# A change to a kernel

A Trainium2 kernel in raw Bass. Each change is traced through the code before it is run; then its result is given, and at the end why.

## The inputs

From the reference program:

~~~python
kernel_name = 'mk_xattn_ffn_d1_seqx_r8_6cfca1'
~~~

The reference program's inputs, by name, type and shape:

~~~text
x: float32 [16, 128, 256]
ctx_2048: float32 [16, 128, 256]
L0_xattn_gamma: float32 []
L0_ffn_Wg: float32 [2, 256]
L0_ffn_W0a: float32 [512, 256]
L0_ffn_b0a: float32 [512]
L0_ffn_W0b: float32 [256, 512]
L0_ffn_b0b: float32 [256]
L0_ffn_W1a: float32 [512, 256]
L0_ffn_b1a: float32 [512]
L0_ffn_W1b: float32 [256, 512]
L0_ffn_b1b: float32 [256]
~~~

## The kernel

This version passes the check below.

~~~python
from contextlib import ExitStack
import concourse.bass as bass
from concourse import mybir
F32 = mybir.dt.float32
BF16 = mybir.dt.bfloat16
ACT = mybir.ActivationFunctionType
ALU = mybir.AluOpType
AX = mybir.AxisListType
B, C, L = 16, 128, 256
HEADS = 8
DH = C // HEADS
LC = L // 128
EXPERTS = 2
HID = 2 * L
HM = HID // 128
UNITS = EXPERTS * HM
PAIR = 2
TOK = PAIR * C
SLOTS = 4
EPS = 1e-5
SCALE = float(DH) ** -0.5
Q_PARTS = (0, 0, 0, 1, 1, 2)
K_PARTS = (0, 1, 2, 0, 1, 0)
STACK = DH * len(Q_PARTS)
ROWS = STACK + 2
STACK_INC = 16 * len(Q_PARTS)
ORDER = (0, 2, 4, 6, 1, 3, 5, 7)
STEPS = B // PAIR
LOOPS = (STEPS - 2) // 2
LAST_C = 5
LD_INC = 4 * 16
def count(i, c, per=1, plus=0):
    return i * (SLOTS * per) + (c * per + plus)
def rounds(i, c, per):
    return i * per + (c // SLOTS + 1) * per
def at_least(i, c, n):
    return c >= n
def prepares(i, c):
    return not isinstance(i, int) or c + 2 < B
def has_next(i, c):
    return not isinstance(i, int) or c + 1 < B
def build(nc, x, ctx, vt_pad, w1, w2, b1, b2, wg, gamma, out):
    with ExitStack() as stack:
        def sb(name, shape, dt=F32):
            return stack.enter_context(nc.sbuf_tensor(name, shape, dt))
        def pb(name, shape, dt=F32):
            return stack.enter_context(nc.psum_tensor(name, shape, dt))
        def sem(name):
            return stack.enter_context(nc.semaphore(name))
        xt = sb("xt", [128, SLOTS, L])
        qk = sb("qk", [128, SLOTS, 2, L])
        vt = sb("vt", [128, SLOTS, LC, HEADS, 32])
        w1t = sb("w1t", [128, LC, EXPERTS, HID])
        w2t = sb("w2t", [128, UNITS, L])
        b1t = sb("b1t", [128, UNITS])
        wgb = sb("wgb", [128, EXPERTS, L])
        gam = sb("gam", [128, 1])
        identf = sb("identf", [128, 128])
        identb = sb("identb", [128, 128], BF16)
        half = sb("half", [128, 2, 32])
        onesb = sb("onesb", [128, 128], BF16)
        power = sb("power", [128, 1])
        bias_f = sb("bias_f", [128, EXPERTS * L])
        bias_r = sb("bias_r", [128, EXPERTS * L])
        bias_p = sb("bias_p", [128, 3, EXPERTS * L], BF16)
        bias_rows = sb("bias_rows", [128, EXPERTS * L], BF16)
        mv1 = sb("mv1", [128, 2, 16])
        mv2 = sb("mv2", [128, 2, 16])
        rest = sb("rest", [128, 2, L])
        parts = sb("parts", [128, 2, 2, 3, L], BF16)
        qkst = sb("qkst", [128, SLOTS, HEADS, 2, L], BF16)
        nmax = sb("nmax", [128, 2, LC, HEADS])
        mparts = sb("mparts", [128, 2, LC, 2, HEADS], BF16)
        mrow = sb("mrow", [2 * HEADS, 2, L], BF16)
        P = sb("P", [128, 2, HEADS, LC, L])
        psum_l = sb("psum_l", [128, 2, HEADS, L])
        rden = sb("rden", [128, L])
        att = sb("att", [128, L])
        x1 = sb("x1", [128, SLOTS, L])
        xn = sb("xn", [128, 2, L])
        gate_prod = sb("gate_prod", [128, 2, L])
        logit = sb("logit", [128, SLOTS, EXPERTS])
        mask = sb("mask", [128, SLOTS, EXPERTS])
        xnT = sb("xnT", [128, 2, LC, TOK])
        hid = sb("hid", [128, 2, UNITS, TOK])
        yt = sb("yt", [128, 2, L])
        y = sb("y", [128, 2, L])
        smax = [pb(f"smax{n}", [128, LC, L]) for n in range(2)]
        st = [pb(f"st{n}", [128, LC, L]) for n in range(2)]
        od = pb("od", [128, 2, L])
        ff = [pb(f"ff{n}", [128, 2, TOK]) for n in range(2)]
        tr = pb("tr", [128, 512])
        tr_x = tr[:, 0:LC * 128].rearrange("p (a t) -> p a t", a=LC)
        tr_m = tr[0:2 * HEADS, 256:384].bitcast(BF16)
        s_ld = [sem(f"s_ld{n}") for n in range(SLOTS)]
        s_w = sem("s_w")
        s_small = sem("s_small")
        s_stk = [sem(f"s_stk{n}") for n in range(SLOTS)]
        s_mst = [sem(f"s_mst{n}") for n in range(SLOTS)]
        s_st = [sem(f"s_st{n}") for n in range(2)]
        s_const = sem("s_const")
        s_ones = sem("s_ones")
        s_bias = sem("s_bias")
        s_stat1, s_aggr1, s_var1, s_rstd1, s_qn = map(sem, ("s_stat1", "s_aggr1", "s_var1", "s_rstd1", "s_qn"))
        s_hi, s_rest, s_mid, s_rest2, s_lo = map(sem, ("s_hi", "s_rest", "s_mid", "s_rest2", "s_lo"))
        s_smax = sem("s_smax")
        s_max = sem("s_max")
        s_mhi, s_mmid = sem("s_mhi"), sem("s_mmid")
        s_mT = sem("s_mT")
        s_mrow = sem("s_mrow")
        s_sc = sem("s_sc")
        s_exp = sem("s_exp")
        s_add = sem("s_add")
        s_pv = sem("s_pv")
        s_rden, s_att, s_x1 = sem("s_rden"), sem("s_att"), sem("s_x1")
        s_stat2, s_aggr2, s_var2, s_rstd2, s_xn = map(sem, ("s_stat2", "s_aggr2", "s_var2", "s_rstd2", "s_xn"))
        s_logit = sem("s_logit")
        s_mask = sem("s_mask")
        s_xT, s_xTc = sem("s_xT"), sem("s_xTc")
        s_g1 = sem("s_g1")
        s_hid = sem("s_hid")
        s_g2 = sem("s_g2")
        s_y0, s_y = sem("s_y0"), sem("s_y")
        block = stack.enter_context(nc.Block())
        def steps(eng, step, tail):
            step(0, 0, first=True)
            with eng.Fori(0, LOOPS) as i:
                step(i, 2)
                step(i, 4)
            step(0, 2 * (STEPS - 1), last=True)
            tail()
        def half_steps(eng, start, rest, tail):
            rest(0, 0, ffn=False)
            start(0, 1)
            rest(0, 1, ffn=False)
            start(0, 2)
            with eng.Fori(0, LOOPS) as i:
                for c in (2, 3, 4, 5):
                    rest(i, c)
                    start(i, c + 1)
            rest(0, 14)
            start(0, 15)
            rest(0, 15)
            tail()
        @block.sync
        def _(sp):
            def slot_free(i, c):
                if not (c < SLOTS and isinstance(i, int)):
                    sp.wait_ge(s_x1, count(i, c, 1, -3))
            def load(i, c):
                s = c % SLOTS
                b = count(i, c)
                sp.dma_start(xt[:, s, :], x[b]).then_inc(s_ld[s], 16)
                for n, src in enumerate((x, ctx)):
                    sp.dma_start(qk[:, s, n, :], src[b].rearrange("(h d) l -> d h l", d=DH)).then_inc(s_ld[s], 16)
                sp.dma_start(vt[:, s, :, :, :].rearrange("p a h d -> p (a h d)"), vt_pad[b]).then_inc(s_ld[s], 16)
            def stacks(i, c, early=False):
                s = c % SLOTS
                six = parts[:, c % 2, :, :, :].rearrange("p n a l -> p (n a) l")
                order = list(enumerate(zip(Q_PARTS, K_PARTS)))
                if early:
                    order.sort(key=lambda entry: max(entry[1]))
                else:
                    sp.wait_ge(s_lo, count(i, c, 1, 1))
                for r, (qp, kp) in order:
                    if early:
                        sp.wait_ge((s_hi, s_mid, s_lo)[max(qp, kp)], count(i, c, 1, 1))
                    sp.dma_start(qkst[DH * r:DH * (r + 1), s, :, :, :],
                                 six[:, qp:kp + 4:kp + 3 - qp, :]).then_inc(s_stk[s], 16)
            def max_rows(i, c):
                sp.wait_ge(s_mrow, count(i, c, 1, 1))
                sp.dma_start(qkst[STACK:ROWS, c % SLOTS, :, 0, :], mrow[:, c % 2, :]).then_inc(s_mst[c % SLOTS], 16)
            def store(i, c):
                sp.wait_ge(s_y, count(i, c, 1, 1))
                sp.wait_ge(s_small, 64)
                sp.dma_start(out[count(i, c)], y[:, c % 2, :]).then_inc(s_st[c % 2], 16)
            def phase(i, c, last=False, ffn=True):
                n_left = B - c if last else SLOTS
                ends = c == LAST_C and not isinstance(i, int)
                if n_left > 3:
                    if ends:
                        sp.wait_ge(s_small, 64)
                    slot_free(i, c + 3)
                    if ends:
                        with sp.If(i < LOOPS - 1):
                            load(nc.s_assert_within(i, 0, LOOPS - 2), c + 3)
                    else:
                        load(i, c + 3)
                if n_left > 1 and c % 2 == 0:
                    max_rows(i, c + 1)
                if n_left > 2:
                    stacks(i, c + 2)
                if n_left > 1 and c % 2:
                    max_rows(i, c + 1)
                if c % 2 and ffn:
                    store(i, c - 3)
                    store(i, c - 2)
            load(0, 0)
            load(0, 1)
            sp.dma_start(bias_f[:, :], b2.partition_broadcast(128)).then_inc(s_small, 16)
            sp.dma_start(gam[:, :], gamma.partition_broadcast(128)).then_inc(s_small, 16)
            sp.dma_start(wgb[:, :, :].rearrange("p a c -> p (a c)"), wg.partition_broadcast(128)).then_inc(s_small, 16)
            sp.dma_start(b1t[:, :], b1).then_inc(s_small, 16)
            stacks(0, 0, early=True)
            stacks(0, 1, early=True)
            load(0, 2)
            max_rows(0, 0)
            sp.dma_start(w1t[:, :, :, :].rearrange("p a e f -> p (a e f)"), w1).then_inc(s_w, 16)
            sp.dma_start(w2t[:, :, :].rearrange("p u l -> p (u l)"), w2).then_inc(s_w, 16)
            def step(i, c, first=False, last=False):
                phase(i, c, last, not first)
                phase(i, c + 1, last, not first)
            def tail():
                store(0, B - 2)
                store(0, B - 1)
                for n in range(2):
                    sp.wait_ge(s_st[n], 16 * (B // 2 + 1))
            steps(sp, step, tail)
        @block.gpsimd
        def _(pool):
            pool.memset(identf[:, :], 0.0).then_inc(s_const, 1)
            pool.memset(power[:, :], -0.5).then_inc(s_const, 1)
            pool.memset(half[:, :, :], 0.0).then_inc(s_const, 1)
            pool.wait_ge(s_const, 3)
            pool.affine_select(out=identf[:, :], in_=identf[:, :], compare_op=ALU.not_equal, fill=1.0,
                               base=0, pattern=[[-1, 128]], channel_multiplier=1).then_inc(s_const, 1)
            for e in range(2):
                pool.memset(half[:, e, 16 * e:16 * e + 16], 1.0).then_inc(s_const, 1)
            pool.wait_ge(s_const, 6)
            pool.tensor_copy(identb[:, :], identf[:, :]).then_inc(s_const, 1)
            def rstd(i, c, mv, s_var, s_rstd):
                pool.wait_ge(s_var, count(i, c, 1, 1))
                pool.tensor_tensor(mv[:, c % 2, 11:12], mv[:, c % 2, 10:11], power[:, :], ALU.pow).then_inc(s_rstd, 1)
            def rest1(i, c):
                if not (c < 1 and isinstance(i, int)):
                    pool.wait_ge(s_lo, count(i, c))
                pool.wait_ge(s_hi, count(i, c, 1, 1))
                pool.tensor_tensor(rest[:, :, :], qk[:, c % SLOTS, :, :], parts[:, c % 2, :, 0, :],
                                   ALU.subtract).then_inc(s_rest, 1)
            def rest2(i, c):
                pool.wait_ge(s_mid, count(i, c, 1, 1))
                pool.tensor_tensor(parts[:, c % 2, :, 2, :], rest[:, :, :], parts[:, c % 2, :, 1, :],
                                   ALU.subtract).then_inc(s_lo, 1)
            def add(i, c, k):
                h = ORDER[k]
                pool.wait_ge(s_exp, count(i, c, HEADS, k + 1))
                pool.tensor_tensor(psum_l[:, c % 2, h, :], P[:, c % 2, h, 0, :], P[:, c % 2, h, 1, :],
                                   ALU.add).then_inc(s_add, 1)
            for c in range(2):
                rstd(0, c, mv1, s_var1, s_rstd1)
            rest1(0, 1)
            rest2(0, 1)
            def phase(i, c, last=False):
                prep = not last or c + 2 < B
                if not (c < 2 and isinstance(i, int)):
                    pool.wait_ge(s_pv, count(i, c, 1, -1))
                even = c % 2 == 0
                for k in range(HEADS):
                    add(i, c, k)
                    if even and k == 2 and c:
                        rstd(i, c - 1, mv2, s_var2, s_rstd2)
                    if k == 0 and prep:
                        rstd(i, c + 2, mv1, s_var1, s_rstd1)
                    if k == 2 and not even:
                        rstd(i, c - 1, mv2, s_var2, s_rstd2)
                    if k == (5 if even else 2) and prep:
                        rest1(i, c + 2)
                    if k == (7 if even else 3) and prep:
                        rest2(i, c + 2)
            def step(i, c, first=False, last=False):
                phase(i, c, last)
                phase(i, c + 1, last)
            steps(pool, step, lambda: rstd(0, B - 1, mv2, s_var2, s_rstd2))
        @block.vector
        def _(dve):
            for n in range(2):
                dve.sem_inc(s_st[n], 16)
            dve.memset(onesb[:, :], 1.0).then_inc(s_ones, 1)
            dve.memset(bias_rows[:, :], 0.0).then_inc(s_ones, 1)
            def stats(i, c, src, mv, s_stat):
                dve.bn_stats(mv[:, c % 2, 0:6], src).then_inc(s_stat, 1)
            def aggregate(i, c, mv, s_stat, s_aggr):
                dve.wait_ge(s_stat, count(i, c, 1, 1))
                dve.memset(mv[:, c % 2, 12:13], 0.0)
                dve.bn_aggr(mv[:, c % 2, 8:10], mv[:, c % 2, 0:6]).then_inc(s_aggr, 1)
            def add_eps(i, c, mv, s_aggr, s_var):
                dve.wait_ge(s_aggr, count(i, c, 1, 1))
                dve.tensor_scalar_add(mv[:, c % 2, 10:11], mv[:, c % 2, 9:10], EPS).then_inc(s_var, 1)
            def stats1(i, c):
                s = c % SLOTS
                dve.wait_ge(s_ld[s], rounds(i, c, LD_INC))
                stats(i, c, qk[:, s, 0, :], mv1, s_stat1)
            def normalise(i, c, dst, src, mv, s_rstd, s_done):
                m = mv[:, c % 2, :]
                dve.wait_ge(s_rstd, count(i, c, 1, 1))
                dve.tensor_scalar(dst, src, m[:, 8:9], m[:, 11:12], ALU.subtract, ALU.mult).then_inc(s_done, 1)
            def moments1(i, c):
                stats1(i, c)
                aggregate(i, c, mv1, s_stat1, s_aggr1)
                add_eps(i, c, mv1, s_aggr1, s_var1)
            def q_norm(i, c):
                s = c % SLOTS
                normalise(i, c, qk[:, s, 0, :], qk[:, s, 0, :], mv1, s_rstd1, s_qn)
            def take_max(i, c, k):
                dve.wait_ge(s_smax, count(i, c, HEADS, k + 1))
                dve.tensor_reduce(nmax[:, c % 2, :, ORDER[k]], smax[k % 2][:, :, :], AX.X, ALU.max,
                                  negate=True).then_inc(s_max, 1)
            def split_max(i, c):
                dve.wait_ge(s_max, count(i, c + 1, HEADS))
                dve.tensor_copy(mparts[:, c % 2, :, 0, :], nmax[:, c % 2, :, :]).then_inc(s_mhi, 1)
                dve.wait_ge(s_mhi, count(i, c, 1, 1))
                dve.tensor_tensor(mparts[:, c % 2, :, 1, :], nmax[:, c % 2, :, :], mparts[:, c % 2, :, 0, :],
                                  ALU.subtract).then_inc(s_mmid, 1)
            def post_recip(i, c):
                dve.wait_ge(s_pv, count(i, c, 1, 1))
                dve.reciprocal(rden[:, :], od[:, 1, :]).then_inc(s_rden, 1)
            def post_scale(i, c):
                dve.wait_ge(s_rden, count(i, c, 1, 1))
                dve.scalar_tensor_tensor(out=att[:, :], in0=od[:, 0, :], scalar=gam[:, 0:1], in1=rden[:, :],
                                         op0=ALU.mult, op1=ALU.mult).then_inc(s_att, 1)
            def post_add(i, c):
                dve.wait_ge(s_att, count(i, c, 1, 1))
                dve.tensor_tensor(x1[:, c % SLOTS, :], att[:, :], xt[:, c % SLOTS, :], ALU.add).then_inc(s_x1, 1)
            def stats2(i, c):
                dve.wait_ge(s_x1, count(i, c, 1, 1))
                stats(i, c, x1[:, c % SLOTS, :], mv2, s_stat2)
            def x_norm(i, c):
                normalise(i, c, xn[:, c % 2, :], x1[:, c % SLOTS, :], mv2, s_rstd2, s_xn)
            def gate(i, c):
                s = c % SLOTS
                dve.wait_ge(s_xn, count(i, c, 1, 1))
                if not (c < 1 and isinstance(i, int)):
                    dve.wait_ge(s_logit, count(i, c, 2))
                for e in range(EXPERTS):
                    dve.tensor_tensor_reduce(out=gate_prod[:, e, :], in0=xn[:, c % 2, :], in1=wgb[:, e, :],
                                             scale=1.0, scalar=0.0, op0=ALU.mult, op1=ALU.add,
                                             accum_out=logit[:, s, e:e + 1]).then_inc(s_logit, 1)
                dve.wait_ge(s_logit, count(i, c, 2, 2))
                for e, op in enumerate((ALU.is_ge, ALU.is_lt)):
                    dve.tensor_tensor(mask[:, s, e:e + 1], logit[:, s, 0:1], logit[:, s, 1:2], op).then_inc(s_mask, 1)
            def final_0(i, c):
                s, t = c % SLOTS, c % 2
                dve.wait_ge(s_g2, count(i, c, 1, 1))
                dve.wait_ge(s_mask, count(i, c, 2, 2))
                dve.scalar_tensor_tensor(out=yt[:, t, :], in0=ff[t][:, 0, :], scalar=mask[:, s, 0:1],
                                         in1=x1[:, s, :], op0=ALU.mult, op1=ALU.add).then_inc(s_y0, 1)
            def final_1(i, c):
                s, t = c % SLOTS, c % 2
                dve.wait_ge(s_y0, count(i, c, 1, 1))
                dve.wait_ge(s_st[t], i * (SLOTS // 2 * 16) + (c // 2 + 1) * 16)
                dve.scalar_tensor_tensor(out=y[:, t, :], in0=ff[t][:, 1, :], scalar=mask[:, s, 1:2],
                                         in1=yt[:, t, :], op0=ALU.mult, op1=ALU.add).then_inc(s_y, 1)
            def final(i, c):
                final_0(i, c)
                final_1(i, c)
            for c in range(2):
                moments1(0, c)
            q_norm(0, 0)
            dve.wait_ge(s_qn, 1)
            dve.tensor_copy(parts[:, 0, :, 0, :], qk[:, 0, :, :]).then_inc(s_hi, 1)
            q_norm(0, 1)
            dve.wait_ge(s_hi, 1)
            dve.tensor_tensor(rest[:, :, :], qk[:, 0, :, :], parts[:, 0, :, 0, :], ALU.subtract).then_inc(s_rest, 1)
            dve.wait_ge(s_rest, 1)
            dve.tensor_copy(parts[:, 0, :, 1, :], rest[:, :, :]).then_inc(s_mid, 1)
            dve.wait_ge(s_mid, 1)
            dve.tensor_tensor(parts[:, 0, :, 2, :], rest[:, :, :], parts[:, 0, :, 1, :], ALU.subtract).then_inc(s_lo, 1)
            for n in range(SLOTS):
                dve.memset(qkst[STACK:ROWS, n, :, 1, :], 1.0).then_inc(s_ones, 1)
            dve.wait_ge(s_small, 64)
            dve.tensor_copy(bias_p[:, 0, :], bias_f[:, :]).then_inc(s_bias, 1)
            dve.wait_ge(s_bias, 1)
            dve.tensor_tensor(bias_r[:, :], bias_f[:, :], bias_p[:, 0, :], ALU.subtract).then_inc(s_bias, 1)
            dve.wait_ge(s_bias, 2)
            dve.tensor_copy(bias_p[:, 1, :], bias_r[:, :]).then_inc(s_bias, 1)
            dve.wait_ge(s_bias, 3)
            dve.tensor_tensor(bias_p[:, 2, :], bias_r[:, :], bias_p[:, 1, :], ALU.subtract).then_inc(s_bias, 1)
            dve.wait_ge(s_bias, 4)
            dve.wait_ge(s_ones, 2 + SLOTS)
            for n in range(3):
                dve.tensor_copy(bias_rows[32 * n:32 * n + 1, :], bias_p[32 * n:32 * n + 1, n, :]).then_inc(s_bias, 1)
            for k in range(HEADS):
                take_max(0, 0, k)
            split_max(0, 0)
            moments1(0, 2)
            for k in range(4):
                take_max(0, 1, k)
            def start(i, c):
                if c % 2 == 0:
                    post_recip(i, c - 1)
                    if c < B:
                        take_max(i, c + 1, 0)
                    post_scale(i, c - 1)
                    if c < B:
                        take_max(i, c + 1, 1)
                    post_add(i, c - 1)
                    if c < B:
                        take_max(i, c + 1, 2)
                    stats2(i, c - 1)
                    aggregate(i, c - 1, mv2, s_stat2, s_aggr2)
                    add_eps(i, c - 1, mv2, s_aggr2, s_var2)
                    if c >= 4:
                        final_0(i, c - 3)
                    if c < B:
                        take_max(i, c + 1, 3)
                    if c >= 4:
                        final_1(i, c - 3)
            def rest_of(i, c, ffn=True):
                def maxima(*heads):
                    if has_next(i, c):
                        for k in heads:
                            take_max(i, c + 1, k)
                prep = prepares(i, c)
                if c % 2:
                    post_recip(i, c - 1)
                    if prep:
                        stats1(i, c + 2)
                    post_scale(i, c - 1)
                    if prep:
                        aggregate(i, c + 2, mv1, s_stat1, s_aggr1)
                    post_add(i, c - 1)
                    if prep:
                        add_eps(i, c + 2, mv1, s_aggr1, s_var1)
                    maxima(0)
                    stats2(i, c - 1)
                    maxima(1)
                    aggregate(i, c - 1, mv2, s_stat2, s_aggr2)
                    if prep:
                        q_norm(i, c + 2)
                    add_eps(i, c - 1, mv2, s_aggr2, s_var2)
                    maxima(2, 3)
                    x_norm(i, c - 1)
                    maxima(4, 5, 6, 7)
                else:
                    if c:
                        x_norm(i, c - 1)
                    if prep:
                        q_norm(i, c + 2)
                    maxima(4, 5, 6, 7)
                if has_next(i, c):
                    split_max(i, c + 1)
                if c % 2:
                    if isinstance(i, int):
                        if c + 3 < B:
                            moments1(i, c + 3)
                    elif c < LAST_C:
                        moments1(i, c + 3)
                    else:
                        with dve.If(i < LOOPS - 1):
                            moments1(nc.s_assert_within(i, 0, LOOPS - 2), c + 3)
                if c:
                    gate(i, c - 1)
                if ffn and c % 2:
                    final(i, c - 3)
            def tail():
                start(0, B)
                x_norm(0, B - 1)
                gate(0, B - 1)
                final(0, B - 2)
                final(0, B - 1)
            half_steps(dve, start, rest_of, tail)
        @block.scalar
        def _(act):
            def copy_hi(i, c):
                s = c % SLOTS
                act.wait_ge(s_ld[s], rounds(i, c, LD_INC))
                act.wait_ge(s_qn, count(i, c, 1, 1))
                if not (c < 2 and isinstance(i, int)):
                    act.wait_ge(s_stk[s ^ 2], rounds(i, c - 2, STACK_INC))
                act.activation(parts[:, c % 2, :, 0, :], qk[:, s, :, :], ACT.Copy).then_inc(s_hi, 1)
            def copy_mid(i, c):
                act.wait_ge(s_rest, count(i, c, 1, 1))
                act.activation(parts[:, c % 2, :, 1, :], rest[:, :, :], ACT.Copy).then_inc(s_mid, 1)
            def exp(i, c, k):
                act.wait_ge(s_sc, count(i, c, HEADS, k + 1))
                act.activation(P[:, c % 2, ORDER[k], :, :], st[k % 2][:, :, :], ACT.Exp,
                               scale=SCALE).then_inc(s_exp, 1)
            def copy_max_rows(i, c):
                if not (c < 2 and isinstance(i, int)):
                    act.wait_ge(s_mst[(c - 2) % SLOTS], rounds(i, c - 2, 16))
                act.wait_ge(s_mT, count(i, c, 1, 1))
                act.activation(mrow[:, c % 2, :], tr_m, ACT.Copy).then_inc(s_mrow, 1)
            def copy_xT(i, c):
                t = c % 2
                act.wait_ge(s_xT, count(i, c, 1, 1))
                act.activation(xnT[:, c // 2 % 2, :, t * C:(t + 1) * C], tr_x, ACT.Copy).then_inc(s_xTc, 1)
            def hidden(i, c, u):
                if u % 2 == 0:
                    act.wait_ge(s_g1, count(i, c, UNITS // 4, u // 2 + 1))
                act.activation(hid[:, c // 2 % 2, u, :], ff[u // 2 % 2][:, u % 2, :],
                               ACT.Gelu if u < HM else ACT.Relu, bias=b1t[:, u:u + 1]).then_inc(s_hid, 1)
            act.wait_ge(s_hi, 1)
            copy_hi(0, 1)
            copy_mid(0, 1)
            copy_max_rows(0, 0)
            act.wait_ge(s_small, 64)
            def phase(i, c, last=False, ffn=True):
                n_left = B - c if last else SLOTS
                before = not (c < 1 and isinstance(i, int))
                if not (c < 2 and isinstance(i, int)):
                    act.wait_ge(s_pv, count(i, c, 1, -1))
                for k in range(HEADS):
                    exp(i, c, k)
                    if k == (4 if c % 2 == 0 else 2) and n_left > 2:
                        copy_hi(i, c + 2)
                    if k == (6 if c % 2 == 0 else 4) and before:
                        copy_xT(i, c - 1)
                    if k == (7 if c % 2 == 0 else 3) and n_left > 2:
                        copy_mid(i, c + 2)
                    if k == 6 and n_left > 1 and c % 2:
                        copy_max_rows(i, c + 1)
                    if ffn and c % 2 and k in (1, 3):
                        hidden(i, c - 3, k + 3)
                        hidden(i, c - 3, k + 4)
                if c % 2 == 0:
                    if n_left > 1:
                        copy_max_rows(i, c + 1)
                    for u in range(HM):
                        if ffn:
                            hidden(i, c - 2, u)
            def step(i, c, first=False, last=False):
                phase(i, c, last, not first)
                phase(i, c + 1, last, not first)
            def tail():
                copy_xT(0, B - 1)
                for u in range(UNITS):
                    hidden(0, B - 2, u)
            steps(act, step, tail)
        @block.tensor
        def _(pe):
            def scores_for_max(i, c, k):
                s, h = c % SLOTS, ORDER[k]
                if k == 0:
                    pe.wait_ge(s_stk[s], rounds(i, c, STACK_INC))
                if not (c < 1 and k < 2 and isinstance(i, int)):
                    pe.wait_ge(s_max, count(i, c, HEADS, k - 1))
                for a in range(LC):
                    mm = pe.matmul(smax[k % 2][:, a, :], qkst[0:STACK, s, h, 0, a * 128:(a + 1) * 128],
                                   qkst[0:STACK, s, h, 1, :], start=True, stop=True)
                mm.then_inc(s_smax, 1)
            def scores(i, c, k):
                s, h = c % SLOTS, ORDER[k]
                if k == 0:
                    pe.wait_ge(s_mst[s], rounds(i, c, 16))
                if not (c < 1 and k < 2 and isinstance(i, int)):
                    pe.wait_ge(s_exp, count(i, c, HEADS, k - 1))
                for a in range(LC):
                    mm = pe.matmul(st[k % 2][:, a, :], qkst[0:ROWS, s, h, 1, a * 128:(a + 1) * 128],
                                   qkst[0:ROWS, s, h, 0, :], start=True, stop=True)
                mm.then_inc(s_sc, 1)
            def values(i, c, g):
                s, heads = c % SLOTS, ORDER[4 * g:4 * g + 4]
                pe.wait_ge(s_exp, count(i, c, HEADS, 4 * g + 4))
                if g == 0:
                    pe.wait_ge(s_ld[s], rounds(i, c, LD_INC))
                    if not (c < 1 and isinstance(i, int)):
                        pe.wait_ge(s_att, count(i, c))
                for a in range(LC):
                    for j, h in enumerate(heads):
                        pe.matmul(od[32 * j:32 * j + 32, 0, :], vt[:, s, a, h, :], P[:, c % 2, h, a, :],
                                  start=g == 0 and a == 0, stop=False)
            def sums(i, c, g):
                pe.wait_ge(s_add, count(i, c, HEADS, 4 * g + 4))
                for j, h in enumerate(ORDER[4 * g:4 * g + 4]):
                    mm = pe.matmul(od[32 * j:32 * j + 32, 1, :], half[:, g, :], psum_l[:, c % 2, h, :],
                                   start=False, stop=g == 1)
                if g == 1:
                    mm.then_inc(s_pv, 1)
            def transpose_max(i, c):
                pe.wait_ge(s_mmid, count(i, c, 1, 1))
                if not (c < 1 and isinstance(i, int)):
                    pe.wait_ge(s_mrow, count(i, c))
                if not (c < 2 and isinstance(i, int)):
                    pe.wait_ge(s_xTc, count(i, c, 1, -1))
                for a in range(LC):
                    mm = pe.transpose(tr_m[:, a * 128:(a + 1) * 128],
                                      mparts[:, c % 2, a, :, :].rearrange("p m h -> p (m h)"), identb[:, :])
                mm.then_inc(s_mT, 1)
            def transpose_x(i, c):
                pe.wait_ge(s_xn, count(i, c, 1, 1))
                if not (c < 1 and isinstance(i, int)):
                    pe.wait_ge(s_xTc, count(i, c))
                for a in range(LC):
                    mm = pe.transpose(tr_x[:, a, :], xn[:, c % 2, a * 128:(a + 1) * 128], identf[:, :])
                mm.then_inc(s_xT, 1)
            def gemm1(i, c, u):
                e, m = divmod(u, HM)
                if u == 0:
                    pe.wait_ge(s_xTc, count(i, c, 1, 2))
                if u >= 4 and u % 2 == 0:
                    pe.wait_ge(s_hid, count(i, c, UNITS // 2, u - 2))
                for a in range(LC):
                    mm = pe.matmul(ff[u // 2 % 2][:, u % 2, :], w1t[:, a, e, m * 128:(m + 1) * 128],
                                   xnT[:, c // 2 % 2, a, :], start=a == 0, stop=a == LC - 1)
                if u % 2:
                    mm.then_inc(s_g1, 1)
            def gemm2(i, c, n):
                t = c % 2
                pe.wait_ge(s_hid, count(i, c - t, UNITS // 2, UNITS if t or n == 3 else UNITS - 2))
                if n == 0:
                    pe.matmul(ff[t][:, :, :], onesb[:, :], bias_rows[:, :], start=True, stop=False)
                for u in (2 * n, 2 * n + 1):
                    mm = pe.matmul(ff[t][:, u // HM, :], hid[:, c // 2 % 2, u, t * C:(t + 1) * C],
                                   w2t[:, u, :], start=False, stop=u == UNITS - 1)
                if n == 3:
                    mm.then_inc(s_g2, 1)
            pe.wait_ge(s_const, 7)
            for k in range(HEADS):
                scores_for_max(0, 0, k)
            transpose_max(0, 0)
            pe.wait_ge(s_ones, 2 + SLOTS)
            for k in range(4):
                scores(0, 0, k)
                scores_for_max(0, 1, k)
            def start(i, c):
                if c % 2 == 0:
                    for k in range(4):
                        if c < B:
                            scores(i, c, k)
                        if c >= 4:
                            gemm2(i, c - 3, k)
                        if c < B:
                            scores_for_max(i, c + 1, k)
            def rest_of(i, c, ffn=True):
                if c == 1 and isinstance(i, int):
                    pe.wait_ge(s_w, 32)
                    pe.wait_ge(s_bias, 7)
                def maxima(*heads):
                    if has_next(i, c):
                        for k in heads:
                            scores_for_max(i, c + 1, k)
                def hidden(*units):
                    if ffn:
                        for u in units:
                            gemm1(i, c - c % 2 - 2, u)
                def second(n):
                    if ffn:
                        gemm2(i, c - 3, n)
                if c % 2 == 0:
                    scores(i, c, 4)
                    values(i, c, 0)
                    maxima(4)
                    scores(i, c, 5)
                    if c:
                        transpose_x(i, c - 1)
                    maxima(5)
                    scores(i, c, 6)
                    maxima(6)
                    scores(i, c, 7)
                    sums(i, c, 0)
                    maxima(7)
                    hidden(0)
                    if has_next(i, c):
                        transpose_max(i, c + 1)
                    values(i, c, 1)
                    hidden(1, 2, 3)
                    sums(i, c, 1)
                else:
                    hidden(4)
                    scores(i, c, 0)
                    hidden(5)
                    scores(i, c, 1)
                    maxima(0, 1)
                    hidden(6)
                    scores(i, c, 2)
                    maxima(2, 3)
                    hidden(7)
                    scores(i, c, 3)
                    maxima(4)
                    second(0)
                    scores(i, c, 4)
                    maxima(5)
                    transpose_x(i, c - 1)
                    maxima(6)
                    second(1)
                    scores(i, c, 5)
                    maxima(7)
                    values(i, c, 0)
                    scores(i, c, 6)
                    second(2)
                    if has_next(i, c):
                        transpose_max(i, c + 1)
                    scores(i, c, 7)
                    sums(i, c, 0)
                    second(3)
                    values(i, c, 1)
                    sums(i, c, 1)
            def tail():
                start(0, B)
                transpose_x(0, B - 1)
                for u in range(UNITS):
                    gemm1(0, B - 2, u)
                for n in range(8):
                    gemm2(0, B - 2 + n // 4, n % 4)
            half_steps(pe, start, rest_of, tail)
def kernel(x, ctx_2048, L0_xattn_gamma, L0_ffn_Wg, L0_ffn_W0a, L0_ffn_b0a, L0_ffn_W0b, L0_ffn_b0b,
           L0_ffn_W1a, L0_ffn_b1a, L0_ffn_W1b, L0_ffn_b1b):
    import concourse.bacc as bacc
    import numpy as np
    from concourse.bass_utils import run_bass_kernel_spmd
    f = np.ascontiguousarray
    ctx = np.asarray(ctx_2048)
    v = ctx.reshape(B, HEADS // 2, 2, DH, LC, 128).transpose(0, 5, 4, 1, 2, 3)
    vt_pad = np.zeros((B, 128, LC, HEADS // 2, 2, 32), ctx.dtype)
    for e in range(2):
        vt_pad[:, :, :, :, e, 16 * e:16 * e + 16] = v[:, :, :, :, e]
    w1 = np.stack([np.asarray(L0_ffn_W0a), np.asarray(L0_ffn_W1a)])
    w1 = w1.reshape(EXPERTS, HID, LC, 128).transpose(3, 2, 0, 1)
    w2 = np.stack([np.asarray(L0_ffn_W0b), np.asarray(L0_ffn_W1b)])
    w2 = w2.reshape(EXPERTS, L, HM, 128).transpose(3, 0, 2, 1)
    b1 = np.stack([np.asarray(L0_ffn_b0a), np.asarray(L0_ffn_b1a)]).reshape(UNITS, 128).T
    b2 = np.stack([np.asarray(L0_ffn_b0b), np.asarray(L0_ffn_b1b)])
    arrays = {
        "x": f(x), "ctx": f(ctx), "vt_pad": f(vt_pad.reshape(B, 128, -1)),
        "w1": f(w1.reshape(128, -1)), "w2": f(w2.reshape(128, -1)), "b1": f(b1),
        "b2": f(b2.reshape(-1)), "wg": f(np.asarray(L0_ffn_Wg).reshape(-1)),
        "gamma": f(np.asarray(L0_xattn_gamma).reshape(1)),
    }
    nc = bacc.Bacc("TRN2", target_bir_lowering=False, num_devices=1)
    args = [nc.dram_tensor(f"in_{n}", a.shape, F32, kind="ExternalInput").ap() for n, a in arrays.items()]
    out = nc.dram_tensor("out", (B, C, L), F32, kind="ExternalOutput").ap()
    build(nc, *args, out)
    r = run_bass_kernel_spmd(nc, [{f"in_{n}": a for n, a in arrays.items()}], core_ids=[0])
    return r.results[0]["out"]
~~~

## The check

Each version is built for the chip and then run in the instruction-level simulator with its race detector on. The run must end, and the outputs must be finite and agree with the reference within bounds. A version can fail by a data race, a semaphore race, a deadlock, NaN or inf, wrong values, a read of memory that it has not written, or a refusal by the build. The simulator fills memory that was never written with NaN and refuses most reads of bytes that still belong to an earlier tile.

## Change 1, to the kernel above

~~~diff
--- before.py
+++ after.py
@@ -36,7 +36,7 @@
 def at_least(i, c, n):
     return c >= n
 def prepares(i, c):
-    return not isinstance(i, int) or c + 2 < B
+    return not isinstance(i, int) or 0 < c < B - 2
 def has_next(i, c):
     return not isinstance(i, int) or c + 1 < B
 def build(nc, x, ctx, vt_pad, w1, w2, b1, b2, wg, gamma, out):
@@ -188,7 +188,7 @@
                         load(i, c + 3)
                 if n_left > 1 and c % 2 == 0:
                     max_rows(i, c + 1)
-                if n_left > 2:
+                if prepares(i, c):
                     stacks(i, c + 2)
                 if n_left > 1 and c % 2:
                     max_rows(i, c + 1)
@@ -197,13 +197,13 @@
                     store(i, c - 2)
             load(0, 0)
             load(0, 1)
+            load(0, 2)
             sp.dma_start(bias_f[:, :], b2.partition_broadcast(128)).then_inc(s_small, 16)
             sp.dma_start(gam[:, :], gamma.partition_broadcast(128)).then_inc(s_small, 16)
             sp.dma_start(wgb[:, :, :].rearrange("p a c -> p (a c)"), wg.partition_broadcast(128)).then_inc(s_small, 16)
             sp.dma_start(b1t[:, :], b1).then_inc(s_small, 16)
-            stacks(0, 0, early=True)
-            stacks(0, 1, early=True)
-            load(0, 2)
+            for c in range(3):
+                stacks(0, c, early=True)
             max_rows(0, 0)
             sp.dma_start(w1t[:, :, :, :].rearrange("p a e f -> p (a e f)"), w1).then_inc(s_w, 16)
             sp.dma_start(w2t[:, :, :].rearrange("p u l -> p (u l)"), w2).then_inc(s_w, 16)
@@ -249,9 +249,14 @@
             for c in range(2):
                 rstd(0, c, mv1, s_var1, s_rstd1)
             rest1(0, 1)
+            rstd(0, 2, mv1, s_var1, s_rstd1)
             rest2(0, 1)
+            rest1(0, 2)
+            rest2(0, 2)
+            for n in range(SLOTS):
+                pool.memset(qkst[STACK:ROWS, n, :, 1, :], 1.0).then_inc(s_ones, 1)
             def phase(i, c, last=False):
-                prep = not last or c + 2 < B
+                prep = prepares(i, c)
                 if not (c < 2 and isinstance(i, int)):
                     pool.wait_ge(s_pv, count(i, c, 1, -1))
                 even = c % 2 == 0
@@ -365,8 +370,11 @@
             dve.tensor_copy(parts[:, 0, :, 1, :], rest[:, :, :]).then_inc(s_mid, 1)
             dve.wait_ge(s_mid, 1)
             dve.tensor_tensor(parts[:, 0, :, 2, :], rest[:, :, :], parts[:, 0, :, 1, :], ALU.subtract).then_inc(s_lo, 1)
-            for n in range(SLOTS):
-                dve.memset(qkst[STACK:ROWS, n, :, 1, :], 1.0).then_inc(s_ones, 1)
+            moments1(0, 2)
+            q_norm(0, 2)
+            for k in range(HEADS):
+                take_max(0, 0, k)
+            split_max(0, 0)
             dve.wait_ge(s_small, 64)
             dve.tensor_copy(bias_p[:, 0, :], bias_f[:, :]).then_inc(s_bias, 1)
             dve.wait_ge(s_bias, 1)
@@ -379,10 +387,6 @@
             dve.wait_ge(s_ones, 2 + SLOTS)
             for n in range(3):
                 dve.tensor_copy(bias_rows[32 * n:32 * n + 1, :], bias_p[32 * n:32 * n + 1, n, :]).then_inc(s_bias, 1)
-            for k in range(HEADS):
-                take_max(0, 0, k)
-            split_max(0, 0)
-            moments1(0, 2)
             for k in range(4):
                 take_max(0, 1, k)
             def start(i, c):
@@ -492,6 +496,8 @@
             act.wait_ge(s_hi, 1)
             copy_hi(0, 1)
             copy_mid(0, 1)
+            copy_hi(0, 2)
+            copy_mid(0, 2)
             copy_max_rows(0, 0)
             act.wait_ge(s_small, 64)
             def phase(i, c, last=False, ffn=True):
@@ -501,11 +507,11 @@
                     act.wait_ge(s_pv, count(i, c, 1, -1))
                 for k in range(HEADS):
                     exp(i, c, k)
-                    if k == (4 if c % 2 == 0 else 2) and n_left > 2:
+                    if k == (4 if c % 2 == 0 else 2) and prepares(i, c):
                         copy_hi(i, c + 2)
                     if k == (6 if c % 2 == 0 else 4) and before:
                         copy_xT(i, c - 1)
-                    if k == (7 if c % 2 == 0 else 3) and n_left > 2:
+                    if k == (7 if c % 2 == 0 else 3) and prepares(i, c):
                         copy_mid(i, c + 2)
                     if k == 6 and n_left > 1 and c % 2:
                         copy_max_rows(i, c + 1)
~~~

### Trace

1. Hunks in order.
- `prepares`: for int `i` now `0 < c < 14`; false at c = 0, unchanged in the loop and for c = 1, 14, 15.
- SP `phase`: `stacks(i, c + 2)` under `prepares`; `s_lo`, `s_stk`.
- SP prologue: `load(0, 2)` earlier; `stacks(0, 2, early=True)` added, reads `parts[:, 0]`, writes `qkst` slot 2 rows 0:96.
- Pool prologue: `rstd(0, 2)`, `rest1(0, 2)`, `rest2(0, 2)` added; the ones-row memsets of `qkst[96:98, n, :, 1, :]` move here, incrementing `s_ones`.
- Pool `phase`: `prep = prepares(i, c)`.
- DVE prologue: memsets removed; `moments1(0, 2)`, `q_norm(0, 2)`, `take_max(0, 0, k)`, `split_max(0, 0)` ahead of the bias chain.
- ACT prologue: `copy_hi(0, 2)`, `copy_mid(0, 2)` added; `phase` uses `prepares`.

2. Counts. Batch 2 preparation leaves phase c = 0 on SP, Pool, DVE and ACT and appears once in each prologue. In `step(0, 0, first=True)` `prepares(0, 1)` is true, so c = 1 prepares batch 3 as before. Loop trips i = 0..2 with c = 2..5 prepare batches 4..15. At c = 14, 15 `prepares` is false, matching the old `n_left > 2` (2 and 1). Each of `s_hi`, `s_rest`, `s_mid`, `s_lo`, `s_qn`, `s_rstd1` reaches b + 1 for batch b. `s_ones` totals 2 + 4 = 6 = `2 + SLOTS`. Totals agree.

3. Can the prologue deadlock? DVE: `s_hi`=1, `s_rest`=1, `s_mid`=1, `s_lo`=1 for batch 0. ACT `copy_hi(0, 1)` needs `s_qn` ≥ 2, giving `s_hi`=2. Pool `rest1(0, 1)` needs `s_lo` ≥ 1, `s_hi` ≥ 2; then `rstd(0, 2)` needs `s_var1` ≥ 3 from DVE `moments1(0, 2)`, which needs only `s_ld[2]` ≥ 64; `load(0, 2)` is issued with no wait in front. `rest2(0, 1)` needs `s_mid` ≥ 2 from ACT `copy_mid(0, 1)`, giving `s_lo`=2. ACT `copy_hi(0, 2)` needs `s_qn` ≥ 3 (DVE `q_norm(0, 2)` after `s_rstd1` ≥ 3) and `s_stk[0]` ≥ `rounds(0, 0, 96)` = 96, which needs only `s_lo` ≥ 1. Pool `rest1(0, 2)` needs `s_lo` ≥ 2, `s_hi` ≥ 3; `rest2(0, 2)` needs `s_mid` ≥ 3. SP `max_rows(0, 0)` follows `stacks(0, 2)`, which needs `s_lo` ≥ 3, independent of `s_mrow`. PE waits `s_ones` ≥ 6 after `transpose_max(0, 0)`, which needs `split_max(0, 0)`; DVE issues that before its own `s_ones` wait. Pool's memsets depend on none of these. No cycle forms.

4. `mv1[:, 0]` reuse by batch 2. `stats1(0, 2)` writes 0:6, `bn_aggr` writes 8:10, `add_eps` writes 10:11. Earlier readers: `q_norm(0, 0)` (8:9, 11:12), completed by `dve.wait_ge(s_qn, 1)`, as are DVE's `bn_aggr` (0:6) and `add_eps` (9:10) before it; Pool `rstd(0, 0)` read 10:11, completed by the `s_rstd1` ≥ 1 wait in `normalise`. Pool `rstd(0, 2)` overwrites 11:12 after `s_var1` ≥ 3, an increment DVE makes after its `s_qn` ≥ 1 wait. Ordered.

5. `parts[:, 0]` reuse. ACT `copy_hi(0, 2)` overwrites part 0 after `s_stk[0]` ≥ 96, so the six batch-0 DMAs have finished; the last two of those waited `s_lo` ≥ 1, which covers DVE's batch-0 reads. `copy_mid(0, 2)` follows on the same ACT stream after that wait. Pool `rest2(0, 2)` writes part 2 after `s_mid` ≥ 3, which ACT raises after the same `s_stk[0]` wait. The overwrite is safe on all three parts.

6. `rest` (single buffer). `rest1(0, 2)` writes it after `pool.wait_ge(s_lo, count(i, c))` = 2: `rest2(0, 1)` is complete, and it waited `s_mid` ≥ 2, so `copy_mid(0, 1)` is complete too. `rest1(0, 3)` in phase c = 1 waits `s_lo` ≥ 3 likewise.

7. Can a wait be met by different increments? `s_hi`: DVE gives 1; ACT increments only after `act.wait_ge(s_hi, 1)`. `s_rest`: Pool's first follows `s_lo` ≥ 1, after DVE's `s_rest` wait. `s_mid`: ACT's first needs `s_rest` ≥ 2, after `s_lo` ≥ 1. `s_lo`: Pool's first follows `s_lo` ≥ 1. The early `stacks(0, 2)` waits for value 3 on each. `s_ones` now has two producers, but both waits are for the full 6, needing every increment. `s_stk[2]` gets 96 from batch 2; PE `scores_for_max(0, 2, 0)` waits 96, and `copy_hi` for batch 4 waits `s_stk[2]` ≥ 96 as its formula gives. No ambiguous wait.

8. The moved memsets. Destination is SBUF, bf16, partitions 96:98, one quadrant start; GpSimd lists `memset` among its operations and no PSUM is touched. Bytes: rows 96:98, index 1, disjoint from `stacks` (rows 0:96) and `max_rows` (index 0). First reader is `scores(0, 0, 0)` on `qkst[0:ROWS, s, h, 1, ...]`, after `pe.wait_ge(s_ones, 2 + SLOTS)`. `scores_for_max` reads rows 0:96 only. Neighbours on Pool: `rest2(0, 2)` writes `parts`, `add(0, 0, 0)` writes `psum_l`; neither shares bytes with the memsets, so the Trainium skill's warning in "GPSIMD Engine Reference" about consecutive Pool instructions does not bite. The removed DVE block held no waits.

9. DVE reordering. `take_max(0, 0, k)` waits `s_smax` ≥ k + 1; PE waits `s_max` ≥ k − 1 for k ≥ 2, and for batch 1 `count(0, 1, 8, -1)` = 7 at k = 0, so banks `smax[0]`, `smax[1]` remain guarded. `split_max(0, 0)` waits `s_max` ≥ 8. The bias chain keeps `s_small` ≥ 64 and its `s_bias` waits; `bias_rows` copies still follow `s_ones` ≥ 6, covering the zero memset. `gam` and `wgb` are read after the `s_small` wait. `q_norm(0, 2)` writes `qk[:, 2, 0]` in place after `s_rstd1` ≥ 3, which follows `s_stat1` ≥ 3; readers `copy_hi(0, 2)` (`s_qn` ≥ 3) and `rest1(0, 2)` (`s_hi` ≥ 3) come after.

10. Phase c = 0 without preparation: which waits disappear? SP loses `s_lo` ≥ 3, now in the prologue; `load(0, 3)` goes to a fresh slot. ACT loses `s_ld[2]`, `s_qn` ≥ 3, `s_stk[0]`, `s_rest` ≥ 3, all made earlier. Pool loses `s_var1` ≥ 3, `s_lo`, `s_hi`, `s_mid`, all made earlier. In DVE `rest_of(0, 1)`, `stats1(0, 3)` writes `mv1[:, 1]`, last read by `q_norm(0, 1)`; DVE's `take_max(0, 1, k)` waits descend from `s_stk[1]`, hence from `s_qn` ≥ 2. `moments1(0, 4)` overwrites `mv1[:, 0]`; `q_norm(0, 2)` completion reaches DVE through `take_max(0, 2, 0)`, `s_stk[2]`, `s_hi` ≥ 3, `s_qn` ≥ 3. Slot 2 reload for batch 6 waits `s_x1` ≥ 3, downstream of `s_stk[2]` and so of `rest1(0, 2)`.

11. Space and values: no new buffers or semaphores; each batch gets the same arithmetic once.

12. Weighing. Counts balance, the prologue chain has no cycle, and every reuse closes on a printed wait. The riskiest new access is ACT's early overwrite of `parts[:, 0]` in `copy_hi(0, 2)` while batch-0 stack DMAs may read it, closed by `act.wait_ge(s_stk[s ^ 2], rounds(i, c - 2, STACK_INC))`. Next is the Pool memset at partition 96, closed for readers by `pe.wait_ge(s_ones, 2 + SLOTS)`. The version is expected to pass.

Verdict before the run: it passes the check (chance of passing: 88 in 100).

### Result

The version failed with a data race.

~~~text
RaceCondition: Serialization hazard (Pool instruction with Q7 core 6 writing SBUF partitions 96-111 then Pool instruction with Q7 core 0 writing SBUF partitions 96-111): the earlier instruction is Pool instruction #19 and engine Pool is only synchronized with Pool instructions through #18 when the current instruction issues; two Q7 cores both reading, or both writing, the same 16 SBUF partitions at the same time can corrupt data and hang the Pool engine (seen on trn2 hardware). Make the Pool engine wait for the earlier instruction's completion before it issues the current one.
Earlier instruction:
I-325 :  PL TensorTensor wait:S[s_mid]>=3 out=[dt.bfloat16@parts_set+512:[[3072, 128], [768, 2], [1, 256]]] in=[dt.float32@rest_set:[[512, 128], [1, 512]], dt.bfloat16@parts_set+256:[[3072, 128], [768, 2], [1, 256]]] op=AluOpType.subtract  update:S[s_lo]++1
Current instruction:
I-326 :  PL Memset out=[dt.bfloat16@qkst_set+1573120:[[16384, 2], [512, 8], [1, 256]]] mode=Const constant=16256  update:S[s_ones]++1
~~~

## Trying a fix

The message pairs Pool instruction #19, `rest2(0, 2)` (wait `s_mid` >= 3, output `parts`), with the first moved `qkst[STACK:ROWS, n, :, 1, :]` memset. Q7 cores are counted from the operand's start partition: in `rest2(0, 2)` core 6 writes partitions 96-111, while the memset starts at `STACK` = 96, so its two rows fall to core 0. Different bytes do not help; step 8 weighed bytes alone. The added memset loop set this off. Pool knows only #18, through `s_rest` and `s_mid`, so it needs `s_lo` >= 3: one increment from DVE, two from Pool. A wait before the loop covers all four memsets, which share core 0. At the loop's exit, `add(0, 0, 0)` is held by `s_exp`, behind PE's `s_ones` >= 6.

~~~diff
--- before.py
+++ after.py
@@ -254,4 +254,5 @@
             rest1(0, 2)
             rest2(0, 2)
+            pool.wait_ge(s_lo, 3)
             for n in range(SLOTS):
                 pool.memset(qkst[STACK:ROWS, n, :, 1, :], 1.0).then_inc(s_ones, 1)
~~~

The third `s_lo` increment is that of `rest2(0, 2)` itself, so core 6 has finished before core 0 starts the memsets. No cycle arises: that increment needs `s_mid` >= 3 from ACT, reached without `s_ones`, and DVE issues `q_norm(0, 2)` ahead of its `s_ones` wait. The fourth increment comes later on Pool, after the wait. No count or space changes. A second fault hidden behind the first remains the main risk; passing is likely. Chance of passing: 90 in 100.

The patched version passed the check.

The run bears out the cause: with `pool.wait_ge(s_lo, 3)` between `rest2(0, 2)` and the memset loop the check passes, though the patched version was not run on a chip. The patch cures the fault and keeps the whole change, giving up only the overlap of the four memsets with `rest2(0, 2)`.

## Why change 1 failed

Two Q7 cores must not both read, or both write, one 16-partition group at once, even at disjoint bytes; that rule comes from the message. The Trainium skill's "GPSIMD Engine Reference" adds that consecutive Pool instructions are no barrier between cores.

In the passing kernel these memsets ran on DVE, so no Q7 core served them.

The message reports corruption and hangs as seen on trn2.

The trace in hindsight. Step 8 found the pair and dismissed it: "neither shares bytes with the memsets, so the Trainium skill's warning in "GPSIMD Engine Reference" about consecutive Pool instructions does not bite." It did not ask which core serves a write that starts at partition 96.

The code showed the exposure: the memset is the first Pool instruction not starting at partition 0, and in the failing version no completion wait stood in front of it. That core 0 serves its rows comes from the message.

Step 12 closed the memset "for readers" only and ranked it second.

Step 10 orders `moments1(0, 4)` through `take_max(0, 2, 0)`; that holds, since `maxima(0)` precedes it in `rest_of(0, 1)`. The counts in steps 2, 3, 5 and 7 recount correctly. The passing run showed no second fault.

To carry over. When operands of Pool instructions that may run at the same time start at different partitions, work out which Q7 core serves each 16-partition group in each instruction. Where two different cores both read, or both write, one group, look for a wait on the earlier instruction's completion, direct or through other engines, or an explicit drain of Pool, before the later one issues, even if their bytes are disjoint.
